# A change to a kernel

A Trainium2 kernel in raw Bass for eight cores. Each change is traced through the code before it is run; then its result is given, and at the end why.

## The inputs

From the reference program:

~~~python
kernel_name = 'mk_macaron_d1_jaxref_r8_6ba0c9'
~~~

The reference program's inputs, by name, type and shape, before any split over the cores:

~~~text
L0_attn_x: float32 [8, 512, 128]
L0_attn_w_qkv: float32 [384, 128]
L0_attn_w_out: float32 [128, 128]
L0_ffn_cn_w1: float32 [128, 128]
L0_ffn_cn_b1: float32 [128]
L0_ffn_cn_w2: float32 [128, 64]
L0_ffn_cn_b2: float32 [64]
L0_ffn_cn_w3: float32 [64, 32]
L0_ffn_cn_b3: float32 [32]
L0_ffn_cn_w4: float32 [32, 1]
L0_ffn_cn_b4: float32 [1]
L0_ffn_gc_w1: float32 [128, 64]
L0_ffn_gc_b1: float32 [64]
L0_ffn_gc_w2: float32 [64, 32]
L0_ffn_gc_b2: float32 [32]
L0_ffn_gc_w3: float32 [32, 1]
L0_ffn_gc_b3: float32 [1]
L0_ffn_adaptive_range: float32 [1]
~~~

## The kernel

This version passes the check below. Parts that the changes do not touch are left out, as marked.

~~~python
from contextlib import ExitStack
import concourse.bass as bass
from concourse import mybir
P = 128
F32 = mybir.dt.float32
BF16 = mybir.dt.bfloat16
ALU = mybir.AluOpType
ACT = mybir.ActivationFunctionType
AX_X = mybir.AxisListType.X
S, D, H = 512, 128, 16
DH = D // H
T = S // P
HALF_T = T // 2
HS = S // 2
PAIRS = H // 2
CYCLES = 3
EPS = 1e-5
BASE_COUPLING = 0.1
GF_SHARE, TF_SHARE = 0.7, 0.3
SCALE = float(DH) ** -0.5
Q_PARTS = [0, 0, 0, 1, 2, 1]
K_PARTS = [2, 1, 0, 0, 0, 1]
TERMS = len(Q_PARTS)
HC = 64
MAX_COL = TERMS * DH
QUARTER = 4
QUARTERS = H // QUARTER
VC = 32
GROUP = P // VC
GROUPS = H // GROUP
SLOTS = 8
SIDE = QUARTER * QUARTERS * T * HC
BLOCK = 2 * T * 2 * DH
WARM = (9, 2, 1), 9, (2, 3, 2, 11), 6
START_WARM = 3, 4
CYCLE_WARM = 6, 3, 2, 3, 7
RING = 3
LAST = PAIRS - 1
POOL_SPLITS = range(3, LAST)
DVE_TURNS = {4: 7}
PV_TAKEN = {34: 0, 55: 1, 67: 2}
# ... lines 42 to 48 left out
STEP_LIST = dve_steps()
STEPS = len(STEP_LIST)
def last_step(p):
    return STEP_LIST.index(("max", p, T - 1))
# ... lines 53 to 58 left out
        order.append(("exp", h, mt))
    return order, {item: n for n, item in enumerate(order)}
SMALL = [("ident", 128), ("w1", 128), ("w1t", 128), ("rowsign", 1), ("ar", 1), ("gb3", 1), ("b1", 1), ("b2", 1), ("b3", 1),
         ("gb1", 1), ("gb2", 1), ("w2", 64), ("g1", 64), ("w3", 64), ("g2", 32), ("w4", 2), ("g3", 128), ("b1row", 128),
         ("sign", 128), ("half_sign", 128)]
FIRST_SMALL = 128 * 3 + 8
LARGE = [("wqk0", 128), ("wqk1", 128), ("wv", 128), ("wo", D), ("cos", BLOCK), ("sin", BLOCK)]
# ... lines 66 to 71 left out
def macaron_kernel(nc, x, small, large, out):
    with ExitStack() as ctx:
        def sb(name, shape, dt=F32):
            return ctx.enter_context(nc.sbuf_tensor(name, shape, dt))
        ps = ctx.enter_context(nc.psum_tensor("ps", [P, 8, 512], F32))
        CHAIN, ZU, GLOBAL, WARM_BANK = (0, 1), (2, 5), 4, 7
        QK_BANKS, V_BANK = (5, 6), 7
        RING_BANKS, PV_BANK, SCORE_BANK = (0, 7, 1), 6, 2
        DEN_BANKS, ON_BANKS, Y_BANKS, LATE_PV_BANK = (4, 5), (2, 3), (0, 1), 3
        ring, ring_at = ring_order()
        TURN_K, TURN_Q = 0, 1
# ... lines 83 to 85 left out
        def w(name, rows=P):
            return smalls[0:rows, sw[name]]
        def lg(name):
            return larges[:, lw[name]]
        xs = [sb(f"x{i}", [P, T, D]) for i in range(4)]
        xn = sb("xn", [P, T, D])
        tx, tw1, tw2 = sb("tx", [P, T, D]), sb("tw1", [P, T, D]), sb("tw2", [P, T, D])
        out1, out2, acc = sb("out1", [P, T, D]), sb("out2", [P, T, D]), sb("acc", [P, T, D])
        stats, mv = sb("stats", [P, T, 6]), sb("mv", [P, T, 2])
        var, rstd, minus_half = sb("var", [P, T]), sb("rstd", [P, T]), sb("minus_half", [P, T])
        xT = sb("xT", [P, 2, HS])
        z = [None] + [sb(f"z{i}", [P, T, D]) for i in (1, 2)]
        us, zb = sb("us", [P, T, D]), sb("zb", [P, T, D])
        h1, h2, h3 = sb("h1", [P, 2, HS]), sb("h2", [P, 2, P]), sb("h3", [65, 2, P])
        cc = sb("cc", [P, 3, 2, 2])
        gm, gh1, gh2, gth = sb("gm", [P, 2]), sb("gh1", [64, 1]), sb("gh2", [32, 1]), sb("gth", [P, 1])
        s0 = sb("s0", [P, HALF_T])
        gb3h, ar_tf, ar_gf = sb("gb3h", [P, 1]), sb("ar_tf", [P, 1]), sb("ar_gf", [P, 1])
        w1both = smalls[:, sw["w1"].start:sw["w1t"].stop]
        ident_bf = sb("ident_bf", [P, P], BF16)
        table_probe = sb("table_probe", [P, 2])
        qk = sb("qk", [P, QUARTERS - 1, 2, BLOCK])
        rope_a, rope_b, rope = (sb(f"rope{i}", [P, QUARTERS, 2, BLOCK]) for i in range(3))
# ... lines 109 to 120 left out
        def s(name):
            if name not in sems:
                sems[name] = ctx.enter_context(nc.semaphore(name))
            return sems[name]
        for name in ("x_in0 x_in1 small_in rest_in large_in half_ready warm_ready w1t_ready weights_ready vst_ready tok_ready "
                     "ident_ready gh1_ready gh1_done gh2_ready gh2_done gth_ready gth_done s0_done "
                     "qk_ready0 qk_ready1 qk_kept1 qk_kept2 v_ready v_done s_ready s_used ring_ready ring_used k_turned q_turned k_filled q_filled "
                     "pair_filled "
                     "pv_ready pv_used den_ready rden_done on_done onT_ready onT_done proj_ready y2_done "
# ... lines 130 to 134 left out
        for name in ("copied_parts", "dve_m_hi", "dve_m_parts", "pool_m_hi", "pool_m_parts"):
            s(name)
        for a in range(2):
            for name in ("ln_stats ln_mv ln_var ln_rstd xn_done xT_ready xT_done gm_done L1_ready h1_done L2_ready h2_done L3_ready "
                         "h3_done L4_ready th_done zu_ready zb_done us_done c_done z_done u_done out1_done out2_done state_mul "
                         "tx_done tw1_done tw2_done acc_done y_done").split():
                s(f"{name}{a}")
        x_dram = x.rearrange("(p t) d -> p t d", t=T)
        out_dram = out.rearrange("(p t) d -> p t d", t=T)
        tiles = lambda a: slice(HALF_T * a, HALF_T * a + HALF_T)
# ... lines 145 to 190 left out
        def _(sp):
            sp.dma_start(xs[0][:, tiles(0)], x_dram[:, tiles(0)]).then_inc(s("x_in0"), 16)
            sp.dma_start(smalls[:, 0:FIRST_SMALL], small[:, 0:FIRST_SMALL]).then_inc(s("small_in"), 16)
            sp.wait_ge(s("small_in"), 16)
            sp.dma_start(larges[:], large).then_inc(s("large_in"), 16)
            for a in range(2):
                sp.wait_ge(s(f"y_done{a}"), 2 * HALF_T)
                sp.dma_start(out_dram[:, tiles(a)], xs[3][:, tiles(a)]).then_inc(s("out_done"), 16)
            sp.wait_ge(s("out_done"), 32)
        @block.gpsimd
        def _(pool):
# ... lines 202 to 207 left out
            def twist(dst, src, a, done, signs):
                for c in range(2):
                    to, of = slice(64 * c, 64 * c + 64), slice(64 - 64 * c, 128 - 64 * c)
                    sign = signs[:, to].unsqueeze(1).to_broadcast([P, HALF_T, 64])
                    last = nc.gpsimd.tensor_tensor(dst[:, tiles(a), to], src[:, tiles(a), of], sign, ALU.mult)
                last.then_inc(s(f"{done}{a}"), 1)
# ... lines 214 to 222 left out
            def attention_constants():
                nc.gpsimd.memset(vst[:].rearrange("p t h c -> p (t h c)"), 0.0).then_inc(s("vst_ready"), 1)
                pool.wait_ge(s("vst_ready"), 1)
                nc.gpsimd.memset(vst[:].rearrange("p t h c -> p (t h) c")[:, :, DH:DH + 1], 1.0)\
                    .then_inc(s("vst_ready"), 1)
            def feed_forward(n):
                for a in (1, 0):
                    pool.wait_ge(s(f"xn_done{a}"), HALF_T * (2 * n + 1))
                for a in range(2):
                    twist(tx, xn, a, "tx_done", w("sign"))
                for a in range(2):
                    state(n, 0, a, out1, tx, xn, "out1_done")
                    pool.wait_ge(s(f"out1_done{a}"), n + 1)
                    twist(tw1, out1, a, "tw1_done", w("sign"))
                for a in range(2):
                    state(n, 1, a, out2, tw1, out1, "out2_done")
                    pool.wait_ge(s(f"out2_done{a}"), n + 1)
                    twist(tw2, out2, a, "tw2_done", w("half_sign"))
            attention_constants()
            pool.wait_ge(s("half_ready"), 1)
            for a in range(2):
                invert(0, a)
            pool.wait_ge(s("rest_in"), 16)
            feed_forward(0)
            for a in range(2):
# ... lines 248 to 277 left out
        def _(dve):
            def token_stats(call, a, src):
                for t in range(HALF_T * a, HALF_T * a + HALF_T):
                    last = nc.vector.bn_stats(stats[:, t], src[:, t])
                last.then_inc(s(f"ln_stats{a}"), 1)
            def aggregate(call, a):
                dve.wait_ge(s(f"ln_stats{a}"), call + 1)
                for t in range(HALF_T * a, HALF_T * a + HALF_T):
                    last = nc.vector.bn_aggr(mv[:, t], stats[:, t])
                last.then_inc(s(f"ln_mv{a}"), 1)
            def variance(call, a):
                dve.wait_ge(s(f"ln_mv{a}"), call + 1)
                nc.vector.tensor_scalar(var[:, tiles(a)], mv[:, tiles(a), 1], EPS, None, ALU.add)\
                    .then_inc(s(f"ln_var{a}"), 1)
            def moments(call, a, src):
                token_stats(call, a, src)
                aggregate(call, a)
                variance(call, a)
            def normalise(call, a, src):
                dve.wait_ge(s(f"ln_rstd{a}"), call + 1)
                for t in range(HALF_T * a, HALF_T * a + HALF_T):
                    nc.vector.tensor_scalar(xn[:, t], src[:, t], mv[:, t, 0:1], rstd[:, t:t + 1],
                                            ALU.subtract, ALU.mult).then_inc(s(f"xn_done{a}"), 1)
            def first_layer(a):
                return ps[:, ZU[a]:ZU[a] + HALF_T, 0:2 * D].rearrange("p t (e d) -> p t e d", e=2)
            def sum_tokens(n, a):
                dve.wait_ge(s(f"xT_done{a}"), 2 * n + 1)
                nc.vector.tensor_reduce(gm[:, a:a + 1], xT[:, a], AX_X, ALU.add).then_inc(s(f"gm_done{a}"), 1)
            def take_z(n, a):
                for k in range(HALF_T):
                    dve.wait_ge(s(f"zu_ready{a}"), HALF_T * n + k + 1)
                    last = nc.vector.tensor_tensor(zb[:, HALF_T * a + k], first_layer(a)[:, k, 0], w("b1row"), ALU.add)
                last.then_inc(s(f"zb_done{a}"), 1)
            def keep_u(n, a):
                nc.vector.tensor_copy(us[:, tiles(a)], first_layer(a)[:, :, 1]).then_inc(s(f"us_done{a}"), 1)
            def coupling(n, c, a):
                it = CYCLES * n + c
                dve.wait_ge(s(f"th_done{a}"), it + 1)
                nc.vector.scalar_tensor_tensor(cc[:, c, a], ps[:, CHAIN[a], HS:HS + HALF_T], ar_tf[:], s0[:], ALU.mult, ALU.add)\
                    .then_inc(s(f"c_done{a}"), 1)
                dve.wait_ge(s(f"c_done{a}"), it + 1)
            def next_z(n, c, a):
                if c == 0:
                    dve.wait_ge(s(f"zb_done{a}"), n + 1)
                else:
                    dve.wait_ge(s(f"u_done{a}"), n + 1)
                for k in range(HALF_T):
                    t = HALF_T * a + k
                    nc.vector.scalar_tensor_tensor(z[c + 1][:, t], first_layer(a)[:, k, 1], cc[:, c, a, k:k + 1],
                                                   (zb, z[1])[c][:, t], ALU.mult, ALU.add).then_inc(s(f"z_done{a}"), 1)
            def next_u(n, a):
                dve.wait_ge(s(f"us_done{a}"), n + 1)
                for k in range(HALF_T):
                    last = nc.vector.scalar_tensor_tensor(first_layer(a)[:, k, 1], first_layer(a)[:, k, 0], cc[:, 0, a, k:k + 1],
                                                          us[:, HALF_T * a + k], ALU.mult, ALU.subtract, reverse1=True)
                last.then_inc(s(f"u_done{a}"), 1)
            def add_second(n, a):
                dve.wait_ge(s(f"out2_done{a}"), n + 1)
                half = lambda v: v[:, tiles(a)].rearrange("p t d -> p (t d)")
                nc.vector.scalar_tensor_tensor(half(acc), half(out2), 0.5, half(xs[2 * n]), ALU.mult, ALU.add)\
                    .then_inc(s(f"acc_done{a}"), 1)
            def finish(n, a):
                dve.wait_ge(s(f"tw2_done{a}"), n + 1)
                dve.wait_ge(s(f"acc_done{a}"), n + 1)
                for k in range(HALF_T):
                    t = HALF_T * a + k
                    nc.vector.scalar_tensor_tensor(xs[2 * n + 1][:, t], tw2[:, t], cc[:, 2, a, k:k + 1], acc[:, t],
                                                   ALU.mult, ALU.add).then_inc(s(f"y_done{a}"), 1)
            def feed_forward(n):
                for a in range(2):
                    sum_tokens(n, a)
                if n == 0:
                    nc.vector.tensor_copy(ident_bf[:], w("ident")).then_inc(s("ident_ready"), 1)
                    dve.wait_ge(s("rest_in"), 16)
                take_z(n, 0)
                dve.wait_ge(s("gth_done"), n + 1)
                nc.vector.tensor_scalar(s0[:], gth[:].to_broadcast([P, HALF_T]), ar_gf[:], BASE_COUPLING, ALU.mult, ALU.add)\
                    .then_inc(s("s0_done"), 1)
                dve.wait_ge(s("s0_done"), n + 1)
                coupling(n, 0, 0)
                next_z(n, 0, 0)
                take_z(n, 1)
                coupling(n, 0, 1)
                next_z(n, 0, 1)
                for a in range(2):
                    keep_u(n, a)
                    next_u(n, a)
                for a in range(2):
                    coupling(n, 1, a)
                    next_z(n, 1, a)
                for a in range(2):
                    add_second(n, a)
                coupling(n, 2, 0)
                finish(n, 0)
                if n == 0:
                    dve.wait_ge(s("y_done0"), HALF_T)
                    token_stats(1, 0, xs[1])
                coupling(n, 2, 1)
                if n == 0:
                    aggregate(1, 0)
                finish(n, 1)
                if n == 0:
                    variance(1, 0)
                    dve.wait_ge(s("y_done1"), HALF_T)
                    moments(1, 1, xs[1])
# ... lines 383 to 387 left out
            for a in range(2):
                dve.wait_ge(s(f"x_in{a}"), 16)
                moments(0, a, xs[0])
            for a in range(2):
                normalise(0, a, xs[0])
            dve.wait_ge(s("small_in"), 16)
            nc.vector.tensor_scalar(w("w1t"), w("w1t"), w("rowsign"), None, ALU.mult).then_inc(s("w1t_ready"), 1)
            nc.vector.tensor_scalar(ar_tf[:], w("ar"), TF_SHARE, None, ALU.mult)
            nc.vector.tensor_scalar(ar_gf[:], w("ar"), GF_SHARE, None, ALU.mult)
            nc.vector.tensor_scalar(gb3h[:], w("gb3"), 0.5, None, ALU.mult).then_inc(s("weights_ready"), 1)
            dve.wait_ge(s("weights_ready"), 2)
            feed_forward(0)
# ... lines 400 to 439 left out
            def residual(a):
                dve.wait_ge(s("proj_ready"), a + 1)
                half = lambda v: v[:, tiles(a)].rearrange("p t d -> p (t d)")
                nc.vector.tensor_tensor(half(xs[2]), ps[:, Y_BANKS[a], 0:HS], half(xs[1]), ALU.add)\
                    .then_inc(s("y2_done"), 1)
            for g in range(GROUPS):
                for a in range(2):
                    divide(g, a)
            residual(0)
            dve.wait_ge(s("y2_done"), 1)
            token_stats(2, 0, xs[2])
            aggregate(2, 0)
            variance(2, 0)
            residual(1)
            dve.wait_ge(s("y2_done"), 2)
            token_stats(2, 1, xs[2])
            aggregate(2, 1)
            variance(2, 1)
            for a in range(2):
                normalise(2, a, xs[2])
            feed_forward(1)
        @block.scalar
        def _(act):
            act.dma_start(xs[0][:, tiles(1)], x_dram[:, tiles(1)]).then_inc(s("x_in1"), 16)
            act.dma_start(smalls[:, FIRST_SMALL:], small[:, FIRST_SMALL:]).then_inc(s("rest_in"), 16)
            def copy(dst, src):
                return nc.scalar.activation(dst, src, ACT.Copy)
            def chain(a, rows, n):
                return ps[0:rows, CHAIN[a], 0:n]
            def take_xT(call, a):
                act.wait_ge(s(f"xT_ready{a}"), call + 1)
                copy(xT[:, a], chain(a, P, HS)).then_inc(s(f"xT_done{a}"), 1)
            def gelu1(it, a):
                act.wait_ge(s(f"L1_ready{a}"), HALF_T * (it + 1))
                bias = {"bias": w("b1")} if it % CYCLES == 0 else {}
                nc.scalar.activation(h1[:, a], chain(a, P, HS), ACT.Gelu, **bias).then_inc(s(f"h1_done{a}"), 1)
            def gelu2(it, a):
                act.wait_ge(s(f"L2_ready{a}"), it + 1)
                nc.scalar.activation(h2[:, a], chain(a, P, P), ACT.Gelu, bias=w("b2")).then_inc(s(f"h2_done{a}"), 1)
            def gelu3(it, a):
                act.wait_ge(s(f"L3_ready{a}"), it + 1)
                nc.scalar.activation(h3[0:64, a], chain(a, 64, P), ACT.Gelu, bias=w("b3", 64)).then_inc(s(f"h3_done{a}"), 1)
            def tanh(it, a):
                act.wait_ge(s(f"L4_ready{a}"), it + 1)
                nc.scalar.activation(ps[:, CHAIN[a], HS:HS + HALF_T], chain(a, P, HALF_T), ACT.Tanh, scale=0.5).then_inc(s(f"th_done{a}"), 1)
            def global1(n):
                act.wait_ge(s("gh1_ready"), n + 1)
                nc.scalar.activation(gh1[:], ps[0:64, GLOBAL, 0:1], ACT.Gelu, bias=w("gb1", 64), scale=1.0 / S)\
                    .then_inc(s("gh1_done"), 1)
            def global2(n):
                act.wait_ge(s("gh2_ready"), n + 1)
                nc.scalar.activation(gh2[:], ps[0:32, GLOBAL, 0:1], ACT.Gelu, bias=w("gb2", 32)).then_inc(s("gh2_done"), 1)
            def global3(n):
                act.wait_ge(s("gth_ready"), n + 1)
                nc.scalar.activation(gth[:], ps[:, GLOBAL, 0:1], ACT.Tanh, bias=gb3h[:], scale=0.5)\
                    .then_inc(s("gth_done"), 1)
            def feed_forward(n):
                first = CYCLES * n
                for a in range(2):
                    take_xT(2 * n, a)
                if n == 0:
                    act.wait_ge(s("weights_ready"), 2)
                    act.wait_ge(s("small_in"), 16)
                for a in range(2):
                    gelu1(first, a)
                global1(n)
                gelu2(first, 0)
                if n:
                    global2(n)
                gelu2(first, 1)
                if n == 0:
                    global2(n)
                gelu3(first, 0)
                global3(n)
                tanh(first, 0)
                gelu3(first, 1)
                tanh(first, 1)
                for it in range(first + 1, first + CYCLES):
                    gelu1(it, 0)
                    gelu2(it, 0)
                    gelu1(it, 1)
                    gelu3(it, 0)
                    gelu2(it, 1)
                    tanh(it, 0)
                    gelu3(it, 1)
                    tanh(it, 1)
            act.wait_ge(s("half_ready"), 1)
            nc.scalar.activation(table_probe[:, 0:1], minus_half[:, 0:1], ACT.Gelu)
            feed_forward(0)
            nc.scalar.activation(table_probe[:, 0:1], minus_half[:, 0:1], ACT.Exp)
            for a in range(2):
                take_xT(1, a)
            halves = lambda v: v.rearrange("p (e n) -> p e n", e=2)
            act.wait_ge(s("first_part0"), 1)
            for e in range(2):
                last = copy(one_side(0, e, 2 * e + 1, 1, 2),
# ... lines 536 to 579 left out
        def _(pe):
            def keep_warm(count, columns=S, bank=WARM_BANK):
                for _ in range(count):
                    nc.tensor.matmul(ps[:, bank, 0:columns], warm[:, 0:P], warm[:, 0:columns], start=True, stop=True)
            def transpose_x(call, a):
                for k in range(HALF_T):
                    pe.wait_ge(s(f"xn_done{a}"), HALF_T * call + k + 1)
                    last = nc.tensor.transpose(ps[:, CHAIN[a], P * k:P * k + P], xn[:, HALF_T * a + k], w("ident"))
                last.then_inc(s(f"xT_ready{a}"), 1)
            def layer1(n, a):
                pe.wait_ge(s(f"xT_done{a}"), 2 * n + 1)
                nc.tensor.matmul(ps[:, CHAIN[a], 0:HS], w("w1"), xT[:, a], start=True, stop=True)\
                    .then_inc(s(f"L1_ready{a}"), HALF_T)
            def turn_z(n, c, a, k):
                pe.wait_ge(s(f"z_done{a}"), 2 * HALF_T * n + HALF_T * (c - 1) + k + 1)
                nc.tensor.transpose(ps[:, CHAIN[a], P * k:P * k + P], z[c][:, HALF_T * a + k], w("ident"))\
                    .then_inc(s(f"L1_ready{a}"), 1)
            def both(n, a, k):
                if k == 0:
                    pe.wait_ge(s("w1t_ready"), 1)
                nc.tensor.matmul(ps[:, ZU[a] + k, 0:2 * D], xT[:, a, P * k:P * k + P], w1both,
                                 start=True, stop=True)\
                    .then_inc(s(f"zu_ready{a}"), 1)
            def layer2(it, a):
                pe.wait_ge(s(f"h1_done{a}"), it + 1)
                for k in range(HALF_T):
                    last = nc.tensor.matmul(ps[64 * k:64 * k + 64, CHAIN[a], 0:P], w("w2"), h1[:, a, P * k:P * k + P],
                                            start=True, stop=True)
                last.then_inc(s(f"L2_ready{a}"), 1)
            def layer3(it, a):
                pe.wait_ge(s(f"h2_done{a}"), it + 1)
                nc.tensor.matmul(ps[0:64, CHAIN[a], 0:P], w("w3"), h2[:, a], start=True, stop=True)\
                    .then_inc(s(f"L3_ready{a}"), 1)
            def layer4(it, a):
                pe.wait_ge(s(f"h3_done{a}"), it + 1)
                nc.tensor.matmul(ps[:, CHAIN[a], 0:HALF_T], h3[:, a], w("w4", 65), start=True, stop=True)\
                    .then_inc(s(f"L4_ready{a}"), 1)
            def global1(n):
                for a in range(2):
                    pe.wait_ge(s(f"gm_done{a}"), n + 1)
                    last = nc.tensor.matmul(ps[0:64, GLOBAL, 0:1], w("g1"), gm[:, a:a + 1], start=(a == 0), stop=(a == 1))
                last.then_inc(s("gh1_ready"), 1)
            def global2(n):
                pe.wait_ge(s("gh1_done"), n + 1)
                nc.tensor.matmul(ps[0:32, GLOBAL, 0:1], w("g2", 64), gh1[:], start=True, stop=True)\
                    .then_inc(s("gh2_ready"), 1)
            def global3(n):
                pe.wait_ge(s("gh2_done"), n + 1)
                nc.tensor.matmul(ps[:, GLOBAL, 0:1], w("g3", 32), gh2[:], start=True, stop=True)\
                    .then_inc(s("gth_ready"), 1)
            def feed_forward(n):
                first = CYCLES * n
                transpose_x(2 * n, 0)
                if n:
                    keep_warm(START_WARM[0], P)
                transpose_x(2 * n, 1)
                if n:
                    keep_warm(START_WARM[1], P)
                for a in range(2):
                    layer1(n, a)
                if n == 0:
                    pe.wait_ge(s("rest_in"), 16)
                global1(n)
                layer2(first, 0)
                both(n, 0, 0)
                layer2(first, 1)
                global2(n)
                layer3(first, 0)
                both(n, 0, 1)
                global3(n)
                layer3(first, 1)
                layer4(first, 0)
                both(n, 1, 0)
                both(n, 1, 1)
                layer4(first, 1)
                fill = CYCLE_WARM
                for c in range(1, CYCLES):
                    it = first + c
                    for k in range(HALF_T):
                        turn_z(n, c, 0, k)
                    keep_warm(fill[0], P)
                    layer2(it, 0)
                    for k in range(HALF_T):
                        turn_z(n, c, 1, k)
                    keep_warm(fill[1], P)
                    layer3(it, 0)
                    layer2(it, 1)
                    keep_warm(fill[2], P)
                    layer4(it, 0)
                    keep_warm(fill[3], P)
                    layer3(it, 1)
                    keep_warm(fill[4], P)
                    layer4(it, 1)
            pe.wait_ge(s("warm_ready"), 1)
            keep_warm(WARM[0][0])
            for a in range(2):
                pe.wait_ge(s(f"ln_var{a}"), 1)
                keep_warm(WARM[0][1 + a])
            pe.wait_ge(s("small_in"), 16)
            feed_forward(0)
            keep_warm(WARM[1])
            transpose_x(1, 0)
            keep_warm(1)
            transpose_x(1, 1)
            keep_warm(1)
            pe.wait_ge(s("large_in"), 16)
            both_halves = xT[:].rearrange("p a s -> p (a s)")
# ... lines 687 to 770 left out
                    last = nc.tensor.transpose(ps[:, DEN_BANKS[a], P * k:P * k + P], oT[:, g, P * t:P * t + P], w("ident"))
# ... lines 772 to 775 left out
                    last = nc.tensor.transpose(ps[:, ON_BANKS[a], P * k:P * k + P], on[:, HALF_T * a + k], w("ident"))
                last.then_inc(s("onT_ready"), 1)
            def project(a):
                pe.wait_ge(s("onT_done"), a + 1)
                for k in range(HALF_T):
                    t = HALF_T * a + k
                    last = nc.tensor.matmul(ps[:, Y_BANKS[a], D * k:D * k + D], onT[:, P * t:P * t + P], lg("wo"),
                                            start=True, stop=True)
                last.then_inc(s("proj_ready"), 1)
# ... lines 785 to 819 left out
            keep_warm(WARM[2][2])
            for a in range(2):
                project(a)
            keep_warm(WARM[2][3])
            feed_forward(1)
def shape_constants(np):
    half = DH // 2
# ... lines 827 to 829 left out
        one = np.stack([v.astype(np.float32).reshape(P, T, half) for v in two], axis=2)
        return np.broadcast_to(one[:, None, :, None], (P, 2, T, 2, 2, half)).reshape(P, BLOCK)
    cos, sin = by_token([np.cos(ang)] * 2), by_token([-np.sin(ang), np.sin(ang)])
    sign = np.repeat(np.array([1, -1, -1, 1], np.float32), 32)
    return {"cos": cos, "sin": sin, "ident": np.eye(P, dtype=np.float32), "sign": np.tile(sign, (P, 1)), "half_sign": np.tile(sign / 2, (P, 1)),
            "rowsign": np.repeat(np.array([-1, 1, 1, -1], np.float32), 32)[:, None]}
def kernel(L0_attn_x, L0_attn_w_qkv, L0_attn_w_out, L0_ffn_cn_w1, L0_ffn_cn_b1, L0_ffn_cn_w2, L0_ffn_cn_b2,
# ... lines 837 to 844 left out
    const = shape_constants(np)
    w_qkv = asarray(L0_attn_w_qkv)
    w1 = asarray(L0_ffn_cn_w1)
    def tall(v, width=1):
        return np.repeat(asarray(v).reshape(1, -1), P, axis=0)[:, :width]
    def fields(layout, found):
        where, width = columns(layout)
        pack = np.zeros((P, width), np.float32)
        for name, v in found.items():
            pack[0:v.shape[0], where[name]] = v
        return pack
    w3 = np.zeros((P, 64), np.float32)
    w4 = np.zeros((65, 2), np.float32)
    w4[64] = asarray(L0_ffn_cn_b4)
# ... lines 859 to 861 left out
    col = lambda v, n=1: np.tile(asarray(v).reshape(-1, 1), (n, 1))
    small = fields(SMALL, {
        "ident": const["ident"], "w1": w1, "w1t": w1[np.r_[64:128, 0:64]], "w2": asarray(L0_ffn_cn_w2), "w3": w3, "w4": w4,
        "g1": asarray(L0_ffn_gc_w1), "g2": asarray(L0_ffn_gc_w2), "g3": np.repeat(asarray(L0_ffn_gc_w3), P, axis=1),
        "sign": const["sign"], "half_sign": const["half_sign"], "b1": col(L0_ffn_cn_b1), "b1row": tall(L0_ffn_cn_b1, D), "b2": col(L0_ffn_cn_b2, 2), "b3": col(L0_ffn_cn_b3, 2),
        "gb1": col(L0_ffn_gc_b1), "gb2": col(L0_ffn_gc_b2), "gb3": tall(L0_ffn_gc_b3),
        "ar": tall(L0_ffn_adaptive_range), "rowsign": const["rowsign"]})
    wq, wk, wv = w_qkv[0:D], w_qkv[D:2 * D], w_qkv[2 * D:3 * D]
# ... lines 870 to 874 left out
    dram = lambda name, shape, kind: nc.dram_tensor(name, shape, F32, kind=kind).ap()
# ... lines 876 to 881 left out
~~~

## The check

Each version is built for the chip and then run in the instruction-level simulator with its race detector on. The run must end, and the outputs must be finite and agree with the reference within bounds. A version can fail by a data race, a semaphore race, a deadlock, NaN or inf, wrong values, a read of memory that it has not written, or a refusal by the build. The simulator fills memory that was never written with NaN and refuses most reads of bytes that still belong to an earlier tile. The race detector takes semaphore waits and drains, with what follows from them, as order. Queue order serves between TensorE's matmuls and transposes, except in the row-tile case below; on another engine it does not order a compute instruction's write after an earlier compute instruction's read, whatever the distance. It also counts as data races, when nothing orders them, two engines on one PSUM bank and 32-partition quadrant, reads included; two matmuls from different row tiles of one tiling mode into one bank and quadrant; and two Pool instructions in which different Q7 cores both read or both write the same 16 partitions, the cores being counted from each operand's start partition. A wait on an engine's compute instruction covers its earlier compute instructions. Most reads of SBUF or PSUM bytes last written under another tensor's name are refused, padding included.

## Change 1, to the kernel above

~~~diff
--- before.py
+++ after.py
@@ -31,8 +31,8 @@
 SLOTS = 8
 SIDE = QUARTER * QUARTERS * T * HC
 BLOCK = 2 * T * 2 * DH
-WARM = (9, 2, 1), 9, (2, 3, 2, 11), 6
-START_WARM = 3, 4
+WARM = 8, 7, (2, 3, 2), 6
+START_WARM = 2, 1, 3
 CYCLE_WARM = 6, 3, 2, 3, 7
 RING = 3
 LAST = PAIRS - 1
@@ -59,7 +59,7 @@
         order.append(("exp", h, mt))
     return order, {item: n for n, item in enumerate(order)}
 SMALL = [("ident", 128), ("w1", 128), ("w1t", 128), ("rowsign", 1), ("ar", 1), ("gb3", 1), ("b1", 1), ("b2", 1), ("b3", 1),
-         ("gb1", 1), ("gb2", 1), ("w2", 64), ("g1", 64), ("w3", 64), ("g2", 32), ("w4", 2), ("g3", 128), ("b1row", 128),
+         ("gb1", 1), ("gb2", 1), ("g1", 64), ("w2", 64), ("w3", 64), ("g2", 32), ("w4", 2), ("g3", 128),
          ("sign", 128), ("half_sign", 128)]
 FIRST_SMALL = 128 * 3 + 8
 LARGE = [("wqk0", 128), ("wqk1", 128), ("wv", 128), ("wo", D), ("cos", BLOCK), ("sin", BLOCK)]
@@ -75,6 +75,7 @@
             return ctx.enter_context(nc.sbuf_tensor(name, shape, dt))
         ps = ctx.enter_context(nc.psum_tensor("ps", [P, 8, 512], F32))
         CHAIN, ZU, GLOBAL, WARM_BANK = (0, 1), (2, 5), 4, 7
+        MEAN_COL, CENTERED_COL = 8, P
         QK_BANKS, V_BANK = (5, 6), 7
         RING_BANKS, PV_BANK, SCORE_BANK = (0, 7, 1), 6, 2
         DEN_BANKS, ON_BANKS, Y_BANKS, LATE_PV_BANK = (4, 5), (2, 3), (0, 1), 3
@@ -94,14 +95,16 @@
         stats, mv = sb("stats", [P, T, 6]), sb("mv", [P, T, 2])
         var, rstd, minus_half = sb("var", [P, T]), sb("rstd", [P, T]), sb("minus_half", [P, T])
         xT = sb("xT", [P, 2, HS])
-        z = [None] + [sb(f"z{i}", [P, T, D]) for i in (1, 2)]
-        us, zb = sb("us", [P, T, D]), sb("zb", [P, T, D])
+        xc = sb("xc", [P, T, D])
+        z = [sb(f"z{i}", [P, T, D]) for i in range(3)]
+        u = [sb(f"u{i}", [P, T, D]) for i in range(2)]
         h1, h2, h3 = sb("h1", [P, 2, HS]), sb("h2", [P, 2, P]), sb("h3", [65, 2, P])
         cc = sb("cc", [P, 3, 2, 2])
-        gm, gh1, gh2, gth = sb("gm", [P, 2]), sb("gh1", [64, 1]), sb("gh2", [32, 1]), sb("gth", [P, 1])
+        gm, gh1, gh2, gth = sb("gm", [P, 1]), sb("gh1", [64, 1]), sb("gh2", [32, 1]), sb("gth", [P, 1])
         s0 = sb("s0", [P, HALF_T])
         gb3h, ar_tf, ar_gf = sb("gb3h", [P, 1]), sb("ar_tf", [P, 1]), sb("ar_gf", [P, 1])
         w1both = smalls[:, sw["w1"].start:sw["w1t"].stop]
+        center, centered = sb("center", [P, P]), sb("centered", [P, 2 * D + 64])
         ident_bf = sb("ident_bf", [P, P], BF16)
         table_probe = sb("table_probe", [P, 2])
         qk = sb("qk", [P, QUARTERS - 1, 2, BLOCK])
@@ -123,7 +126,7 @@
                 sems[name] = ctx.enter_context(nc.semaphore(name))
             return sems[name]
         for name in ("x_in0 x_in1 small_in rest_in large_in half_ready warm_ready w1t_ready weights_ready vst_ready tok_ready "
-                     "ident_ready gh1_ready gh1_done gh2_ready gh2_done gth_ready gth_done s0_done "
+                     "ident_ready center_ready cw_ready cw_done gm_ready gm_done gh1_ready gh1_done gh2_ready gh2_done gth_ready gth_done s0_done "
                      "qk_ready0 qk_ready1 qk_kept1 qk_kept2 v_ready v_done s_ready s_used ring_ready ring_used k_turned q_turned k_filled q_filled "
                      "pair_filled "
                      "pv_ready pv_used den_ready rden_done on_done onT_ready onT_done proj_ready y2_done "
@@ -135,8 +138,8 @@
         for name in ("copied_parts", "dve_m_hi", "dve_m_parts", "pool_m_hi", "pool_m_parts"):
             s(name)
         for a in range(2):
-            for name in ("ln_stats ln_mv ln_var ln_rstd xn_done xT_ready xT_done gm_done L1_ready h1_done L2_ready h2_done L3_ready "
-                         "h3_done L4_ready th_done zu_ready zb_done us_done c_done z_done u_done out1_done out2_done state_mul "
+            for name in ("ln_stats ln_mv ln_var ln_rstd xc_done xn_done xT_ready xT_done L1_ready h1_done L2_ready h2_done L3_ready "
+                         "h3_done L4_ready th_done z_ready u_ready us_done c_done z_done u_done out1_done out2_done state_mul "
                          "tx_done tw1_done tw2_done acc_done y_done").split():
                 s(f"{name}{a}")
         x_dram = x.rearrange("(p t) d -> p t d", t=T)
@@ -236,6 +239,7 @@
                     twist(tw1, out1, a, "tw1_done", w("sign"))
                 for a in range(2):
                     state(n, 1, a, out2, tw1, out1, "out2_done")
+                for a in range(2):
                     pool.wait_ge(s(f"out2_done{a}"), n + 1)
                     twist(tw2, out2, a, "tw2_done", w("half_sign"))
             attention_constants()
@@ -300,16 +304,23 @@
                                             ALU.subtract, ALU.mult).then_inc(s(f"xn_done{a}"), 1)
             def first_layer(a):
                 return ps[:, ZU[a]:ZU[a] + HALF_T, 0:2 * D].rearrange("p t (e d) -> p t e d", e=2)
-            def sum_tokens(n, a):
-                dve.wait_ge(s(f"xT_done{a}"), 2 * n + 1)
-                nc.vector.tensor_reduce(gm[:, a:a + 1], xT[:, a], AX_X, ALU.add).then_inc(s(f"gm_done{a}"), 1)
+            def scaled(n, dst, src, t):
+                if n == 0:
+                    return nc.vector.tensor_scalar(dst[:, t], src, rstd[:, t:t + 1], -1.0, ALU.mult, ALU.mult)
+                return nc.vector.tensor_scalar(dst[:, t], src, rstd[:, t:t + 1], None, ALU.mult)
             def take_z(n, a):
-                for k in range(HALF_T):
-                    dve.wait_ge(s(f"zu_ready{a}"), HALF_T * n + k + 1)
-                    last = nc.vector.tensor_tensor(zb[:, HALF_T * a + k], first_layer(a)[:, k, 0], w("b1row"), ALU.add)
-                last.then_inc(s(f"zb_done{a}"), 1)
-            def keep_u(n, a):
-                nc.vector.tensor_copy(us[:, tiles(a)], first_layer(a)[:, :, 1]).then_inc(s(f"us_done{a}"), 1)
+                dve.wait_ge(s(f"ln_rstd{a}"), 2 * n + 1)
+                for k in range(HALF_T):
+                    dve.wait_ge(s(f"z_ready{a}"), HALF_T * n + k + 1)
+                    scaled(n, z[0], first_layer(a)[:, k, 0], HALF_T * a + k).then_inc(s(f"z_done{a}"), 1)
+            def take_u(n, a):
+                for k in range(HALF_T):
+                    dve.wait_ge(s(f"u_ready{a}"), HALF_T * n + k + 1)
+                    last = scaled(n, u[0], first_layer(a)[:, k, 1], HALF_T * a + k)
+                last.then_inc(s(f"us_done{a}"), 1)
+            def take_mean(n):
+                dve.wait_ge(s("gm_ready"), n + 1)
+                nc.vector.tensor_copy(gm[:], ps[:, GLOBAL, MEAN_COL:MEAN_COL + 1]).then_inc(s("gm_done"), 1)
             def coupling(n, c, a):
                 it = CYCLES * n + c
                 dve.wait_ge(s(f"th_done{a}"), it + 1)
@@ -317,19 +328,17 @@
                     .then_inc(s(f"c_done{a}"), 1)
                 dve.wait_ge(s(f"c_done{a}"), it + 1)
             def next_z(n, c, a):
-                if c == 0:
-                    dve.wait_ge(s(f"zb_done{a}"), n + 1)
-                else:
-                    dve.wait_ge(s(f"u_done{a}"), n + 1)
+                dve.wait_ge(s(f"{('us_done', 'u_done')[c]}{a}"), n + 1)
+                dve.wait_ge(s(f"z_done{a}"), HALF_T * (CYCLES * n + c + 1))
                 for k in range(HALF_T):
                     t = HALF_T * a + k
-                    nc.vector.scalar_tensor_tensor(z[c + 1][:, t], first_layer(a)[:, k, 1], cc[:, c, a, k:k + 1],
-                                                   (zb, z[1])[c][:, t], ALU.mult, ALU.add).then_inc(s(f"z_done{a}"), 1)
+                    nc.vector.scalar_tensor_tensor(z[c + 1][:, t], u[c][:, t], cc[:, c, a, k:k + 1], z[c][:, t],
+                                                   ALU.mult, ALU.add).then_inc(s(f"z_done{a}"), 1)
             def next_u(n, a):
-                dve.wait_ge(s(f"us_done{a}"), n + 1)
-                for k in range(HALF_T):
-                    last = nc.vector.scalar_tensor_tensor(first_layer(a)[:, k, 1], first_layer(a)[:, k, 0], cc[:, 0, a, k:k + 1],
-                                                          us[:, HALF_T * a + k], ALU.mult, ALU.subtract, reverse1=True)
+                for k in range(HALF_T):
+                    t = HALF_T * a + k
+                    last = nc.vector.scalar_tensor_tensor(u[1][:, t], z[0][:, t], cc[:, 0, a, k:k + 1], u[0][:, t],
+                                                          ALU.mult, ALU.subtract, reverse1=True)
                 last.then_inc(s(f"u_done{a}"), 1)
             def add_second(n, a):
                 dve.wait_ge(s(f"out2_done{a}"), n + 1)
@@ -344,23 +353,28 @@
                     nc.vector.scalar_tensor_tensor(xs[2 * n + 1][:, t], tw2[:, t], cc[:, 2, a, k:k + 1], acc[:, t],
                                                    ALU.mult, ALU.add).then_inc(s(f"y_done{a}"), 1)
             def feed_forward(n):
-                for a in range(2):
-                    sum_tokens(n, a)
+                if n == 0:
+                    normalise(0, 0, xs[0])
+                take_z(n, 0)
+                take_z(n, 1)
+                take_mean(n)
+                if n:
+                    normalise(2, 0, xs[2])
+                normalise(2 * n, 1, xs[2 * n])
+                take_u(n, 0)
                 if n == 0:
                     nc.vector.tensor_copy(ident_bf[:], w("ident")).then_inc(s("ident_ready"), 1)
-                    dve.wait_ge(s("rest_in"), 16)
-                take_z(n, 0)
+                    nc.vector.tensor_scalar(center[:], w("ident"), -1.0 / D, None, ALU.add).then_inc(s("center_ready"), 1)
                 dve.wait_ge(s("gth_done"), n + 1)
                 nc.vector.tensor_scalar(s0[:], gth[:].to_broadcast([P, HALF_T]), ar_gf[:], BASE_COUPLING, ALU.mult, ALU.add)\
                     .then_inc(s("s0_done"), 1)
                 dve.wait_ge(s("s0_done"), n + 1)
                 coupling(n, 0, 0)
                 next_z(n, 0, 0)
-                take_z(n, 1)
+                take_u(n, 1)
                 coupling(n, 0, 1)
                 next_z(n, 0, 1)
                 for a in range(2):
-                    keep_u(n, a)
                     next_u(n, a)
                 for a in range(2):
                     coupling(n, 1, a)
@@ -388,8 +402,6 @@
             for a in range(2):
                 dve.wait_ge(s(f"x_in{a}"), 16)
                 moments(0, a, xs[0])
-            for a in range(2):
-                normalise(0, a, xs[0])
             dve.wait_ge(s("small_in"), 16)
             nc.vector.tensor_scalar(w("w1t"), w("w1t"), w("rowsign"), None, ALU.mult).then_inc(s("w1t_ready"), 1)
             nc.vector.tensor_scalar(ar_tf[:], w("ar"), TF_SHARE, None, ALU.mult)
@@ -445,18 +457,11 @@
             for g in range(GROUPS):
                 for a in range(2):
                     divide(g, a)
-            residual(0)
-            dve.wait_ge(s("y2_done"), 1)
-            token_stats(2, 0, xs[2])
-            aggregate(2, 0)
-            variance(2, 0)
-            residual(1)
-            dve.wait_ge(s("y2_done"), 2)
-            token_stats(2, 1, xs[2])
-            aggregate(2, 1)
-            variance(2, 1)
-            for a in range(2):
-                normalise(2, a, xs[2])
+            for a in range(2):
+                residual(a)
+            for a in range(2):
+                dve.wait_ge(s("y2_done"), a + 1)
+                moments(2, a, xs[2])
             feed_forward(1)
         @block.scalar
         def _(act):
@@ -469,10 +474,13 @@
             def take_xT(call, a):
                 act.wait_ge(s(f"xT_ready{a}"), call + 1)
                 copy(xT[:, a], chain(a, P, HS)).then_inc(s(f"xT_done{a}"), 1)
+            def subtract_mean(a, k):
+                t = HALF_T * a + k
+                act.wait_ge(s(f"ln_mv{a}"), 1)
+                nc.scalar.activation(xc[:, t], xs[0][:, t], ACT.Identity, bias=mv[:, t, 0:1], scale=-1.0).then_inc(s(f"xc_done{a}"), 1)
             def gelu1(it, a):
                 act.wait_ge(s(f"L1_ready{a}"), HALF_T * (it + 1))
-                bias = {"bias": w("b1")} if it % CYCLES == 0 else {}
-                nc.scalar.activation(h1[:, a], chain(a, P, HS), ACT.Gelu, **bias).then_inc(s(f"h1_done{a}"), 1)
+                nc.scalar.activation(h1[:, a], chain(a, P, HS), ACT.Gelu, bias=w("b1")).then_inc(s(f"h1_done{a}"), 1)
             def gelu2(it, a):
                 act.wait_ge(s(f"L2_ready{a}"), it + 1)
                 nc.scalar.activation(h2[:, a], chain(a, P, P), ACT.Gelu, bias=w("b2")).then_inc(s(f"h2_done{a}"), 1)
@@ -484,7 +492,7 @@
                 nc.scalar.activation(ps[:, CHAIN[a], HS:HS + HALF_T], chain(a, P, HALF_T), ACT.Tanh, scale=0.5).then_inc(s(f"th_done{a}"), 1)
             def global1(n):
                 act.wait_ge(s("gh1_ready"), n + 1)
-                nc.scalar.activation(gh1[:], ps[0:64, GLOBAL, 0:1], ACT.Gelu, bias=w("gb1", 64), scale=1.0 / S)\
+                nc.scalar.activation(gh1[:], ps[0:64, GLOBAL, 0:1], ACT.Gelu, bias=w("gb1", 64), scale=(-1.0, 1.0)[n] / S)\
                     .then_inc(s("gh1_done"), 1)
             def global2(n):
                 act.wait_ge(s("gh2_ready"), n + 1)
@@ -495,22 +503,37 @@
                     .then_inc(s("gth_done"), 1)
             def feed_forward(n):
                 first = CYCLES * n
-                for a in range(2):
-                    take_xT(2 * n, a)
                 if n == 0:
+                    subtract_mean(0, 0)
+                    subtract_mean(0, 1)
+                    subtract_mean(1, 0)
+                    take_xT(0, 0)
+                    subtract_mean(1, 1)
+                    take_xT(0, 1)
                     act.wait_ge(s("weights_ready"), 2)
                     act.wait_ge(s("small_in"), 16)
-                for a in range(2):
-                    gelu1(first, a)
-                global1(n)
+                    act.wait_ge(s("rest_in"), 16)
+                else:
+                    for a in range(2):
+                        take_xT(2, a)
+                gelu1(first, 0)
+                if n == 0:
+                    global1(n)
                 gelu2(first, 0)
                 if n:
+                    global1(n)
+                    gelu1(first, 1)
                     global2(n)
-                gelu2(first, 1)
-                if n == 0:
+                else:
                     global2(n)
+                    gelu1(first, 1)
                 gelu3(first, 0)
-                global3(n)
+                if n:
+                    gelu2(first, 1)
+                    global3(n)
+                else:
+                    global3(n)
+                    gelu2(first, 1)
                 tanh(first, 0)
                 gelu3(first, 1)
                 tanh(first, 1)
@@ -527,6 +550,8 @@
             nc.scalar.activation(table_probe[:, 0:1], minus_half[:, 0:1], ACT.Gelu)
             feed_forward(0)
             nc.scalar.activation(table_probe[:, 0:1], minus_half[:, 0:1], ACT.Exp)
+            act.wait_ge(s("cw_ready"), 1)
+            copy(centered[:], ps[:, GLOBAL, CENTERED_COL:CENTERED_COL + 2 * D + 64]).then_inc(s("cw_done"), 1)
             for a in range(2):
                 take_xT(1, a)
             halves = lambda v: v.rearrange("p (e n) -> p e n", e=2)
@@ -581,25 +606,52 @@
             def keep_warm(count, columns=S, bank=WARM_BANK):
                 for _ in range(count):
                     nc.tensor.matmul(ps[:, bank, 0:columns], warm[:, 0:P], warm[:, 0:columns], start=True, stop=True)
-            def transpose_x(call, a):
-                for k in range(HALF_T):
-                    pe.wait_ge(s(f"xn_done{a}"), HALF_T * call + k + 1)
-                    last = nc.tensor.transpose(ps[:, CHAIN[a], P * k:P * k + P], xn[:, HALF_T * a + k], w("ident"))
-                last.then_inc(s(f"xT_ready{a}"), 1)
-            def layer1(n, a):
-                pe.wait_ge(s(f"xT_done{a}"), 2 * n + 1)
-                nc.tensor.matmul(ps[:, CHAIN[a], 0:HS], w("w1"), xT[:, a], start=True, stop=True)\
-                    .then_inc(s(f"L1_ready{a}"), HALF_T)
+            def transpose_x(call, a, k):
+                t = HALF_T * a + k
+                if call == 0:
+                    pe.wait_ge(s(f"xc_done{a}"), k + 1)
+                elif call == 1:
+                    pe.wait_ge(s(f"xn_done{a}"), HALF_T + k + 1)
+                else:
+                    pe.wait_ge(s("y2_done"), a + 1)
+                one = nc.tensor.transpose(ps[:, CHAIN[a], P * k:P * k + P], (xc, xn, xs[2])[call][:, t], w("ident"))
+                if k == HALF_T - 1:
+                    one.then_inc(s(f"xT_ready{a}"), 1)
+            def transpose_half(call, a):
+                for k in range(HALF_T):
+                    transpose_x(call, a, k)
             def turn_z(n, c, a, k):
-                pe.wait_ge(s(f"z_done{a}"), 2 * HALF_T * n + HALF_T * (c - 1) + k + 1)
+                pe.wait_ge(s(f"z_done{a}"), HALF_T * (CYCLES * n + c) + k + 1)
                 nc.tensor.transpose(ps[:, CHAIN[a], P * k:P * k + P], z[c][:, HALF_T * a + k], w("ident"))\
                     .then_inc(s(f"L1_ready{a}"), 1)
-            def both(n, a, k):
-                if k == 0:
+            def first_weights(n, name):
+                if n == 0:
+                    return w(name)
+                return centered[:, {"w1": slice(0, D), "w1t": slice(D, 2 * D), "g1": slice(2 * D, 2 * D + 64)}[name]]
+            def first_product(n, name, column, a, k):
+                return nc.tensor.matmul(ps[:, ZU[a] + k, column:column + D], xT[:, a, P * k:P * k + P], first_weights(n, name),
+                                        start=True, stop=True)
+            def product_z(n, a):
+                pe.wait_ge(s(f"xT_done{a}"), 2 * n + 1)
+                if n:
+                    pe.wait_ge(s("cw_done"), 1)
+                for k in range(HALF_T):
+                    first_product(n, "w1", 0, a, k).then_inc(s(f"z_ready{a}"), 1)
+            def product_u(n, a, k):
+                if n == 0 and a == 0 and k == 0:
                     pe.wait_ge(s("w1t_ready"), 1)
-                nc.tensor.matmul(ps[:, ZU[a] + k, 0:2 * D], xT[:, a, P * k:P * k + P], w1both,
-                                 start=True, stop=True)\
-                    .then_inc(s(f"zu_ready{a}"), 1)
+                first_product(n, "w1t", D, a, k).then_inc(s(f"u_ready{a}"), 1)
+            def mean(n):
+                for t in range(T):
+                    pe.wait_ge(s(f"ln_rstd{t // HALF_T}"), 2 * n + 1)
+                    last = nc.tensor.matmul(ps[:, GLOBAL, MEAN_COL:MEAN_COL + 1], (xc, xs[2])[n][:, t], rstd[:, t:t + 1],
+                                            start=(t == 0), stop=(t == T - 1))
+                last.then_inc(s("gm_ready"), 1)
+            def center_weights():
+                pe.wait_ge(s("center_ready"), 1)
+                nc.tensor.matmul(ps[:, GLOBAL, CENTERED_COL:CENTERED_COL + 2 * D], center[:], w1both, start=True, stop=True)
+                nc.tensor.matmul(ps[:, GLOBAL, CENTERED_COL + 2 * D:CENTERED_COL + 2 * D + 64], center[:], w("g1"),
+                                 start=True, stop=True).then_inc(s("cw_ready"), 1)
             def layer2(it, a):
                 pe.wait_ge(s(f"h1_done{a}"), it + 1)
                 for k in range(HALF_T):
@@ -615,10 +667,9 @@
                 nc.tensor.matmul(ps[:, CHAIN[a], 0:HALF_T], h3[:, a], w("w4", 65), start=True, stop=True)\
                     .then_inc(s(f"L4_ready{a}"), 1)
             def global1(n):
-                for a in range(2):
-                    pe.wait_ge(s(f"gm_done{a}"), n + 1)
-                    last = nc.tensor.matmul(ps[0:64, GLOBAL, 0:1], w("g1"), gm[:, a:a + 1], start=(a == 0), stop=(a == 1))
-                last.then_inc(s("gh1_ready"), 1)
+                pe.wait_ge(s("gm_done"), n + 1)
+                nc.tensor.matmul(ps[0:64, GLOBAL, 0:1], first_weights(n, "g1"), gm[:], start=True, stop=True)\
+                    .then_inc(s("gh1_ready"), 1)
             def global2(n):
                 pe.wait_ge(s("gh1_done"), n + 1)
                 nc.tensor.matmul(ps[0:32, GLOBAL, 0:1], w("g2", 64), gh1[:], start=True, stop=True)\
@@ -627,31 +678,62 @@
                 pe.wait_ge(s("gh2_done"), n + 1)
                 nc.tensor.matmul(ps[:, GLOBAL, 0:1], w("g3", 32), gh2[:], start=True, stop=True)\
                     .then_inc(s("gth_ready"), 1)
+            def turn_half(n, c, a):
+                for k in range(HALF_T):
+                    turn_z(n, c, a, k)
+            def first_cycle():
+                transpose_half(0, 0)
+                transpose_x(0, 1, 0)
+                product_z(0, 0)
+                transpose_x(0, 1, 1)
+                mean(0)
+                turn_half(0, 0, 0)
+                product_z(0, 1)
+                pe.wait_ge(s("rest_in"), 16)
+                global1(0)
+                layer2(0, 0)
+                turn_half(0, 0, 1)
+                global2(0)
+                product_u(0, 0, 0)
+                layer3(0, 0)
+                global3(0)
+                layer2(0, 1)
+                layer4(0, 0)
+                product_u(0, 0, 1)
+                layer3(0, 1)
+                product_u(0, 1, 0)
+                product_u(0, 1, 1)
+                layer4(0, 1)
+            def fourth_cycle():
+                keep_warm(START_WARM[0], P)
+                transpose_half(2, 0)
+                keep_warm(START_WARM[1], P)
+                transpose_half(2, 1)
+                keep_warm(START_WARM[2], P)
+                product_z(1, 0)
+                product_z(1, 1)
+                turn_half(1, 0, 0)
+                mean(1)
+                product_u(1, 0, 0)
+                turn_half(1, 0, 1)
+                layer2(CYCLES, 0)
+                global1(1)
+                product_u(1, 0, 1)
+                layer3(CYCLES, 0)
+                product_u(1, 1, 0)
+                global2(1)
+                layer2(CYCLES, 1)
+                global3(1)
+                layer4(CYCLES, 0)
+                layer3(CYCLES, 1)
+                product_u(1, 1, 1)
+                layer4(CYCLES, 1)
             def feed_forward(n):
                 first = CYCLES * n
-                transpose_x(2 * n, 0)
-                if n:
-                    keep_warm(START_WARM[0], P)
-                transpose_x(2 * n, 1)
-                if n:
-                    keep_warm(START_WARM[1], P)
-                for a in range(2):
-                    layer1(n, a)
                 if n == 0:
-                    pe.wait_ge(s("rest_in"), 16)
-                global1(n)
-                layer2(first, 0)
-                both(n, 0, 0)
-                layer2(first, 1)
-                global2(n)
-                layer3(first, 0)
-                both(n, 0, 1)
-                global3(n)
-                layer3(first, 1)
-                layer4(first, 0)
-                both(n, 1, 0)
-                both(n, 1, 1)
-                layer4(first, 1)
+                    first_cycle()
+                else:
+                    fourth_cycle()
                 fill = CYCLE_WARM
                 for c in range(1, CYCLES):
                     it = first + c
@@ -671,16 +753,14 @@
                     keep_warm(fill[4], P)
                     layer4(it, 1)
             pe.wait_ge(s("warm_ready"), 1)
-            keep_warm(WARM[0][0])
-            for a in range(2):
-                pe.wait_ge(s(f"ln_var{a}"), 1)
-                keep_warm(WARM[0][1 + a])
+            keep_warm(WARM[0])
             pe.wait_ge(s("small_in"), 16)
             feed_forward(0)
+            center_weights()
             keep_warm(WARM[1])
-            transpose_x(1, 0)
+            transpose_half(1, 0)
             keep_warm(1)
-            transpose_x(1, 1)
+            transpose_half(1, 1)
             keep_warm(1)
             pe.wait_ge(s("large_in"), 16)
             both_halves = xT[:].rearrange("p a s -> p (a s)")
@@ -820,7 +900,6 @@
             keep_warm(WARM[2][2])
             for a in range(2):
                 project(a)
-            keep_warm(WARM[2][3])
             feed_forward(1)
 def shape_constants(np):
     half = DH // 2
@@ -863,7 +942,7 @@
     small = fields(SMALL, {
         "ident": const["ident"], "w1": w1, "w1t": w1[np.r_[64:128, 0:64]], "w2": asarray(L0_ffn_cn_w2), "w3": w3, "w4": w4,
         "g1": asarray(L0_ffn_gc_w1), "g2": asarray(L0_ffn_gc_w2), "g3": np.repeat(asarray(L0_ffn_gc_w3), P, axis=1),
-        "sign": const["sign"], "half_sign": const["half_sign"], "b1": col(L0_ffn_cn_b1), "b1row": tall(L0_ffn_cn_b1, D), "b2": col(L0_ffn_cn_b2, 2), "b3": col(L0_ffn_cn_b3, 2),
+        "sign": const["sign"], "half_sign": const["half_sign"], "b1": col(L0_ffn_cn_b1), "b2": col(L0_ffn_cn_b2, 2), "b3": col(L0_ffn_cn_b3, 2),
         "gb1": col(L0_ffn_gc_b1), "gb2": col(L0_ffn_gc_b2), "gb3": tall(L0_ffn_gc_b3),
         "ar": tall(L0_ffn_adaptive_range), "rowsign": const["rowsign"]})
     wq, wk, wv = w_qkv[0:D], w_qkv[D:2 * D], w_qkv[2 * D:3 * D]
~~~

### Trace

1. Hunks in order.
 - Constants: `WARM`, `START_WARM`; `SMALL` drops `b1row` and swaps `g1`/`w2`.
 - Names: `MEAN_COL` 8 and `CENTERED_COL` 128 in bank 4; buffers `xc`, `z[0]`, `u`, `center`, `centered`; `gm` becomes [P,1].
 - Semaphores: adds `center_ready cw_* gm_ready gm_done xc_done z_ready u_ready`; drops `zu_ready zb_done gm_done{a}`.
 - Pool: the second `state` loop is split from its twists.
 - DVE: `take_z`, `take_u`, `take_mean`, new `next_z`/`next_u`; `normalise` moves inside `feed_forward`; residuals precede moments.
 - ACT: `subtract_mean`, bias `b1` in every cycle, new order, copy into `centered`.
 - PE: z and u products split, `mean`, `center_weights`, `first_cycle`, `fourth_cycle`.

2. Arithmetic. `subtract_mean` gives `xc = mean - x`. For n=0 `scaled` multiplies by rstd and -1.0, so z is (x-mean)·rstd·w1. `gm` is minus the token sum, and global1's scale is -1/S. For n=1 raw `xs[2]` is turned; `center` is I-1/128, symmetric, so the product is C·W and x·C·W·rstd is the same z. `g1` is centered too, with scale +1/S. Old `zb` carried b1 and cycles 1 and 2 had no bias; now z has none and every `gelu1` has b1. `next_u` used z without b1 before, and `z[0]` has none. Values agree.

3. Are the counts right? `z_done` gains 2 from `take_z` and 2 from each of two `next_z`: 6 per n. `turn_z` waits for 2(3n+c)+k+1: n=0,c=0 gives 1,2; n=0,c=1 gives 3,4; n=1,c=2 gives 11,12. `next_z` waits 2, 4, then 8, 10. `L1_ready` gains 2 per iteration; `gelu1` waits 2(it+1), up to 12. `xn_done` still gains 2 per call; call 1 transposes wait for 3,4 and Pool for 2 and 6. `xT_ready` rises once per call on the second half. All match.

4. Can PE write a u product while DVE reads z in the same bank? Banks are 2,3 for a=0 and 5,6 for a=1. `product_u(0,0,0)` writes bank 2 columns 128:256 behind `turn_half(0,0,0)`, which waited `z_done0`≥2, both z reads. `product_u(0,1,0)` on bank 5 follows `turn_half(0,0,1)`. For n=1, `product_u(1,0,0)` follows `z_done0`≥8, and both a=1 products follow `z_done1`≥8. `take_u` k=0 reads one bank while PE fills the other. No collision.

5. Does start=True on u wipe z? The Trainium skill's page on PSUM says that `first_mm` clears bits and not data, and z has been read anyhow.

6. Bank 4. `mean` is four matmuls at column 8, with no other matmul between them; `take_mean` waits `gm_ready`, PE `global1` waits `gm_done`, `global2` waits `gh1_done`, `global3` waits `gh2_done`. ACT's `global3` read precedes later Gelus that PE waits for before `center_weights`. That writes 128:384 and 384:448, within 512. ACT copies 320 columns behind `cw_ready`, then does `take_xT(1)`; PE's attention projection needs that xT. For `mean(1)`, earlier readers of bank 4 on DVE precede `residual`, covered by `y2_done`.

7. Chain banks 0,1. `take_xT` reads before `product_z`, and z transposes wait for `z_done`. In the second FFN, project writes `Y_BANKS` 0,1, `residual(a)` reads them, and `transpose_x(2,a,k)` waits `y2_done`≥a+1, which covers both the PSUM read and `xs[2]`. DVE coupling reads of the tanh column precede the `z_done` for the next transposes.

8. Deadlock, n=0. ACT runs xc(0,0), xc(0,1), xc(1,0), take_xT(0,0), xc(1,1), take_xT(0,1). PE turns half 0, then x(1,0), then `product_z(0,0)` needing take_xT(0,0), then x(1,1). ACT never needs a later PE step. `turn_half(0,0,0)` needs DVE `take_z(0,0)`, behind only `normalise` and stats. `global1` needs `take_mean`, after `take_z(0,1)`, whose product stands earlier on PE. Then ACT: gelu1(0,0), global1, gelu2(0,0), global2, gelu1(0,1), gelu3(0,0), global3, gelu2(0,1); PE: global1, layer2(0,0), turn a=1, global2, layer3(0,0), global3, layer2(0,1), layer4(0,0), layer3(0,1). Each need comes earlier. `take_u(0,0)` waits for a product after layer4(0,0); that layer needs no DVE step behind it.

9. Deadlock, n=1. PE: layer2(3,0), global1, layer3(3,0), global2, layer2(3,1), global3, layer4(3,0), layer3(3,1). ACT: gelu1(3,0), gelu2(3,0), global1, gelu1(3,1), global2, gelu3(3,0), gelu2(3,1), global3, tanh. layer2(3,1) needs gelu1(3,1), after ACT's global1: satisfied by PE's earlier one. `mean(1)` needs both `ln_rstd`≥3; DVE issues both moments before `take_z`. It progresses.

10. Removed waits. DVE's `rest_in` served `b1row`; what remains on DVE (`ident`, `ar`, `gb3`, `rowsign`, `w1t`) is in the first 392 columns. PE still waits `rest_in` before `g1`. Removed `ln_var` waits on PE served only the warm matmuls; xc and rstd have their own.

11. Overwrites. mv is rewritten by `aggregate(1,0)`; ACT's xc reads precede `th_done`, which DVE has awaited. rstd is rewritten by Pool's inversion, whose body is left out; DVE issues the next variance after `gm_ready` and its own scaled reads. DVE over its own reads: `u[0]` reads by `next_u` are covered by the `u_done` wait; `z[0]` likewise; call-2 mv writes follow the `y2_done` wait. xn call 1 overwrites what Pool read, but `finish` waited `tw2_done` for both halves. `gm` and `centered` are safe through `gth_done` and single writing.

12. Pool split: does running `state(n,1,1)` before `out2_done0` is awaited hurt? It takes half-tiles by `a`; its body is left out, and twist on each half still waits. `finish(n,0)` only waits longer; `coupling(n,1,1)`, issued before it, needs no `tw2`.

13. Operands: Identity with an SBUF [P,1] bias, fp32 PSUM reads by DVE, and matmul outputs of at most 256 columns are legal. Columns are packed by name. SBUF grows by about 5 KiB.

14. Nothing is found open. The riskiest new access is PE's u product in a bank that DVE reads for z; `turn_z`'s `z_done` wait closes it. Residual doubt lies in unseen lines using changed names. The forecast is a pass.

Verdict before the run: it passes the check (chance of passing: 86 in 100).

### Result

The version passed the check. It also gave the right result on a Trainium2 chip.

## Why change 1 passed

A near version failed with a data race:

~~~text
PsumBankConflict: PSUM bank conflict (core 0): DVE READ(ps) and the earlier PE WRITE(ps) both use PSUM bank 2, partitions 0-31, and nothing orders them: the earlier instruction is PE instruction #501 and engine DVE is only synchronized with PE instructions through #497.
Prior Instruction I-1677 :  PE Matmult out=[dt.float32@ps_set+1152:[[4096, 128], [1, 128]]] in=[dt.float32@centered_set+128:[[320, 128], [1, 128]], dt.float32@xT_set:[[512, 128], [1, 128]]] start_tensor_calc=True stop_tensor_calc=True tile_size=(128, 128) tile_position=(0, 0)  update:S[u_ready0]++1
[cut]
~~~

From that version to this one:

~~~diff
--- before.py
+++ after.py
@@ -713,13 +713,13 @@
                 product_z(1, 0)
                 product_z(1, 1)
-                product_u(1, 0, 0)
-                product_u(1, 0, 1)
                 turn_half(1, 0, 0)
                 mean(1)
+                product_u(1, 0, 0)
                 turn_half(1, 0, 1)
                 layer2(CYCLES, 0)
                 global1(1)
+                product_u(1, 0, 1)
+                layer3(CYCLES, 0)
                 product_u(1, 1, 0)
-                layer3(CYCLES, 0)
                 global2(1)
                 layer2(CYCLES, 1)
~~~

The easiest break was PSUM bank 2. In the last feed-forward `product_z(1, 0)` writes z to columns 0:128 of banks 2 and 3. `product_u` later writes columns 128:256 of the same banks, from which DVE copies z out in `take_z`. Disjoint columns do not help: the Trainium skill's PSUM page forbids a TensorE write and a VectorE read on one bank and quadrant together, whatever the address.

`turn_half(1, 0, 0)` keeps it right. Its `turn_z` waits for `z_done0` at 7 and 8, and `scaled(...).then_inc(s(f"z_done{a}"), 1)` raises that count once each z tile is read. `product_u(1, 0, 0)` and `product_u(1, 0, 1)` stand behind it on PE. For `a` = 1, `turn_half(1, 0, 1)` does the same with `z_done1`.

The near version had both a = 0 u products ahead of `turn_half(1, 0, 0)`. Its message names PE #501 writing at offset 1152 = 2·512 + 128, bank 2, with `update:S[u_ready0]++1`: `product_u(1, 0, 0)`. DVE knew PE only through #497, four matmuls earlier, which fits the first matmul of `product_z(1, 0)`. The DVE read is therefore likely the first one in `take_z(1, 0)`; the printed part of the message does not name the line. The near version's effect on a chip is not run.

The trace in hindsight. The forecast was right, and for the right cause: step 4 asked about a u product in a bank from which DVE reads z, and closed it with the `z_done` waits, recounted here as 7 and 8 for n=1. Step 8 is false where it says `take_z(0,0)` is "behind only `normalise` and stats". DVE also waits for `small_in`, runs four weight operations and waits `weights_ready` at 2 first. One of the two increments of `weights_ready` is not in the printed lines. The rstd part of step 11 and step 12 rested on left-out bodies of `invert` and `state`, and step 6 partly on the left-out `divide`. The passing run settles those doubts for the simulator's check; the chip run shows only a right result.

To carry over. When one matmul that wrote into a PSUM bank is split into two issued at different times, check that PE waits for the other engine's read of the first result before it writes the second into that bank and quadrant, even at other columns, or that this read waits for both matmuls.
